# A change to a kernel

A Trainium2 kernel in raw Bass. Each change is traced through the code before it is run; then its result is given, and at the end why.

## The inputs

From the reference program:

~~~python
kernel_name = 'mk_xattn_ffn_d1_seqx_r4_9196b7'
~~~

The reference program's inputs, by name, type and shape:

~~~text
x: float32 [4, 512, 512]
ctx_1024: float32 [4, 512, 256]
L0_xattn_in_proj_w: float32 [512, 256]
L0_xattn_conv_w: float32 [512, 1, 4]
L0_xattn_conv_b: float32 [512]
L0_xattn_x_proj_w: float32 [48, 512]
L0_xattn_dt_proj_w: float32 [512, 16]
L0_xattn_dt_proj_b: float32 [512]
L0_xattn_A_log: float32 [512, 16]
L0_xattn_D: float32 [512]
L0_ffn_gate_w: float32 [16, 512]
L0_ffn_w_gate_up: float32 [16, 512, 704]
L0_ffn_w_down: float32 [16, 352, 512]
L0_ffn_shared_gate_up: float32 [512, 1408]
L0_ffn_shared_down: float32 [704, 512]
~~~

## The kernel

This version passes the check below. Parts that the changes do not touch are left out, as marked.

~~~python
import concourse.bass as bass
from concourse import mybir
from contextlib import ExitStack
F32 = mybir.dt.float32
I32 = mybir.dt.int32
U32 = mybir.dt.uint32
F32R = mybir.dt.float32r
ALU = mybir.AluOpType
ACT = mybir.ActivationFunctionType
AX = mybir.AxisListType
P = 128
B, L = 4, 512
DM, H = 256, 512
DT, NE = H // P, 16
NS, RK = 16, 16
NX = RK + 1 + 2 * NS
I = 352
IT = [(0, 128), (128, 128), (256, 96)]
KH = H // P
T = B * L
NT = T // P
TB = L // P
K = 2
UNITS = T * K // P + NE - 1
SPARE = 2 * P
EPS = 1e-5
GRP = 4
NG = NS // GRP
STEPS = DT * NS
RING_H, RING_G, RING_P = 3, 6, 2
POOL_N = (1, 5, 9, 13)
DVE_N = tuple(n for n in range(NS) if n not in POOL_N)
ORDER = (0, 2, 3, 1, 4, 6, 7, 5, 8, 10, 11, 9, 12, 14, 15, 13)
NV, NP = len(DVE_N), len(POOL_N)
SKIP_AT, DU_AT = 8, 2
EXPS_AT, SOFT_AT, LOGS_AT, GAP_AT, CLEAR_AT = (3, 4, 5, 6), 7, 8, (11, 12, 13, 14), 10
RSTD_AFTER = 1
BEYOND = 2240
SWISH_AFTER = 0
SPLIT = 10
PE_AT = (3, 3, 4, 4, 5, 5, 6, 6, 7, 7, 8, 8, 9, 9, 9, 10, 10)
LATE_AT = (0, 0, 0, 1, 1, 2, 2, 3, 3, 5, 5, 6, 6, 6, 6, 6, 6)
XN_TURN_AT = (12, 9)
MOMENTS_AT, VARIANCE_AT, OFFSET_AT = 0, (10, 1), (13, 4)
GATE_AT, HT_AT, XN_AT, XNT_AT = (6, 8), 2, (14, 10), (15, 15)
TAKE_AT, LOGITS_AT, GATED_AT, HIDDEN_AT, STATS_AT, ADD_AT = 2, 5, 4, (9, 13), (8, 1), 15
def last_in_bank(k):
    if k >= RING_H:
        return k - RING_H
    return max(m for m in range(STEPS) if m % RING_H == k) - STEPS
def by_vector(n):
    return sum(m < n for m in DVE_N)
def by_pool(n):
    return sum(m < n for m in POOL_N)
def program(nc, x, ctxT, inT, convw, convb, xpT, dtT, dtb, alog, dskip, gateT, wgu, wdn, sgu, sdn, out):
    bc_d = nc.dram_tensor("bc_scratch", [B, 2 * NS, L], F32, kind="Internal").ap()
    u_d = nc.dram_tensor("u_scratch", [B, P, DT, L], F32, kind="Internal").ap()
    dt_d = nc.dram_tensor("dt_scratch", [B, P, DT, L], F32, kind="Internal").ap()
    sz_d = nc.dram_tensor("silu_z_scratch", [B, P, DT, L], F32, kind="Internal").ap()
    x1_d = nc.dram_tensor("x1_scratch", [T, H], F32, kind="Internal").ap()
    xn_d = nc.dram_tensor("xn_scratch", [T + SPARE, H], F32, kind="Internal").ap()
    def batch_rows(t, b):
        return t[bass.ds(b * L, L), :].rearrange("(t p) h -> p t h", p=P)
    with ExitStack() as stack:
        def sb(name, shape, dt=F32):
            return stack.enter_context(nc.sbuf_tensor(name, shape, dt))
        def sem(name):
            return stack.enter_context(nc.semaphore(name))
        bank = [stack.enter_context(nc.psum_tensor(f"bank{i}", [P, 512], F32)) for i in range(8)]
        XIN, XDB, DTP = bank[0:2], bank[2], bank[4:8]
        SZT = ((bank[3], bank[3], bank[2], bank[3]), (bank[3], bank[2], bank[3], bank[2]))
        HS, Y, GU, YO, TP = bank[0:3], bank[3], bank[4:6], bank[6], bank[7]
        G, U = GU
        LG = YO[:, 0:NE]
        RANK, TOT, TABLE = bank[0], bank[3], bank[7]
        TX, TH, ROUNDED = bank[3], bank[7], bank[0:3]
# ... lines 77 to 80 left out
        part = sb("part", [P, 1])
        zero = sb("zero", [P, 1])
        c_conv = sb("c_conv", [P, DT, 4])
        c_convb = sb("c_convb", [P, DT])
# ... lines 85 to 93 left out
        def psb(name, shape, dt=F32):
            return pre.enter_context(nc.sbuf_tensor(name, shape, dt))
# ... lines 96 to 117 left out
        dbu = scan.enter_context(nc.sbuf_tensor("dbu", [P, NS, L], F32))
        gs = scan.enter_context(nc.sbuf_tensor("gs", [P, RING_G, L], F32))
# ... lines 120 to 128 left out
        sb("e_end", [P, (NS + RING_G) * L - 4 * 3 * H - 9 * H - 3 * P])
        xt = sb("xt", [P, TB, H])
        f_st = sb("f_st", [P, TB, 6])
        f_mv = sb("f_mv", [P, TB, 2])
        f_ve = sb("f_ve", [P, TB])
        f_rs = sb("f_rs", [P, TB])
        f_nm = sb("f_nm", [P, TB])
        f_xn = sb("f_xn", [P, 2, H])
        f_xnT = sb("f_xnT", [P, TB, H])
        f_sg = sb("f_sg", [P, 2, I])
# ... lines 139 to 142 left out
        def msb(name, shape, dt=F32):
            return slots.enter_context(nc.sbuf_tensor(name, shape, dt))
# ... lines 145 to 154 left out
        e_gu1 = raw.enter_context(nc.sbuf_tensor("e_gu1", [P, KH, 2 * I], F32))
# ... lines 156 to 193 left out
        bcs = both.enter_context(nc.sbuf_tensor("bcs", [P, 2, NS, L], F32))
# ... lines 195 to 209 left out
        names = """in_loaded conv_loaded const_loaded weights_loaded ctx_loaded z0_loaded z1_loaded consts_made tables_made
            xin_ready acc_ready conv_done u_ready u_stored xd_ready xd_copied bc_stored
            dtp_ready abs_done e_ready sum_ready wm_ready ln_ready gap_ready dt_ready dt_stored
            z_var z_rstd z_norm z_turned sz_ready sz_stored a_exp a_ready pool_step tap_done zstat_done dummy_ready
            u0_loaded u1_loaded d0_loaded d1_loaded x0_loaded x1_loaded s0_loaded s1_loaded
            b0_loaded b1_loaded b2_loaded b3_loaded c0_loaded c1_loaded c2_loaded c3_loaded
            w_ready dbu_ready exp_done scan_done g_ready gp_ready du_ready ymm_done y_taken x1_ready x1_stored
            xt0_loaded xt1_loaded xt2_loaded xt3_loaded var_ready rstd_ready norm_ready xn_ready xn0_stored xn1_stored xnT_ready xnT_copied lg_ready lg_copied
            gate_ready up_ready sg_ready raised swish_ready h_ready hT_ready hT_copied down_ready down_added out_stored
            trash_stored rt_max rt_exp rt_mask rt_rank rt_oh rt_table tables_ready
            gu0_loaded gu1_loaded gate_split gu_split dn_loaded dn_split rounded_done lo_done xT_split e_taken hT_split gidx_ready w_copied
            gx0_loaded gx1_loaded ex_ready exT_copied eg_ready eu_ready esg_ready eh_ready ehT_ready ehT_copied
            ey_ready ey_taken scattered tstat_done route_step idx_step waits_passed""".split()
        s = {n: sem(n) for n in names}
        (in_loaded, conv_loaded, const_loaded, weights_loaded, ctx_loaded, z0_loaded, z1_loaded, consts_made, tables_made,
         xin_ready, acc_ready, conv_done, u_ready, u_stored, xd_ready, xd_copied, bc_stored,
         dtp_ready, abs_done, e_ready, sum_ready, wm_ready, ln_ready, gap_ready, dt_ready, dt_stored,
         z_var, z_rstd, z_norm, z_turned, sz_ready, sz_stored, a_exp, a_ready, pool_step, tap_done, zstat_done,
         dummy_ready) = [s[n] for n in names[:38]]
        z_loaded = [z0_loaded, z1_loaded]
        u_loaded = [s["u0_loaded"], s["u1_loaded"]]
        d_loaded = [s["d0_loaded"], s["d1_loaded"]]
# ... lines 232 to 235 left out
        at = names.index("w_ready")
# ... lines 237 to 241 left out
        xt_loaded = [xt0_loaded, xt1_loaded, xt2_loaded, xt3_loaded]
        xn_stored = [xn0_stored, xn1_stored]
        gu_loaded, gate_split, gu_split, dn_loaded, dn_split = (s["gu0_loaded"], s["gu1_loaded"]), s["gate_split"], s["gu_split"], s["dn_loaded"], s["dn_split"]
        rounded_done, lo_done, xT_split, eu_taken, hT_split = s["rounded_done"], s["lo_done"], s["xT_split"], s["e_taken"], s["hT_split"]
        gx_loaded = [s["gx0_loaded"], s["gx1_loaded"]]
        (gidx_ready, w_copied) = s["gidx_ready"], s["w_copied"]
        at = names.index("ex_ready")
        (ex_ready, exT_copied, eg_ready, eu_ready, esg_ready, eh_ready, ehT_ready, ehT_copied,
         ey_ready, ey_taken, scattered, tstat_done, route_step, idx_step, waits_passed) = [s[n] for n in names[at:at + 15]]
        block = stack.enter_context(nc.Block())
        def held(eng):
            eng.sem_inc(waits_passed)
        def from_one(eng, count):
            eng.sem_inc(count, 1)
        def wait(eng, sem_, count):
            if count > 0:
                eng.wait_ge(sem_, count)
        @block.sync
        def _(sp):
            for count in (out_stored, xn0_stored, xn1_stored):
                from_one(sp, count)
            def load_ctx(b):
                wait(sp, xin_ready, (b - 1) * DT)
                sp.dma_start(p_ctx[b % 2][:], ctxT[b:b + 1].rearrange("a (t p) l -> p (a t) l", p=P)).then_inc(ctx_loaded, 16)
            def load_x(b):
                wait(sp, z_turned, (b - 1) * TB)
                sp.dma_start(p_x[b % 2][:], batch_rows(x, b)).then_inc(z_loaded[b % 2], 16)
            def dt_store(b):
                sp.wait_ge(dt_ready, b * DT + DT)
                sp.dma_start(dt_d[b:b + 1].rearrange("a p t l -> p (a t) l"), p_dt[:]).then_inc(dt_stored, 16)
            def sz_store(b):
                sp.wait_ge(sz_ready, b * TB + TB)
                sp.dma_start(sz_d[b:b + 1].rearrange("a p t l -> p (a t) l"), p_sz[:]).then_inc(sz_stored, 16)
            def u_store(b):
                sp.wait_ge(u_ready, b * DT + DT)
                sp.dma_start(u_d[b:b + 1].rearrange("a p t l -> p (a t) l"), p_u[:]).then_inc(u_stored, 16)
            def bc_store(b):
                sp.wait_ge(xd_copied, b + 1)
                sp.dma_start(bc_d[b:b + 1].rearrange("a n l -> (a n) l"), p_xd[RK + 1:NX, :]).then_inc(bc_stored, 16)
            def load_bc(b, g, which):
                dst, row, done = ((Bs, 0, b_loaded), (Cs, NS, c_loaded))[which]
                src = bc_d[bass.ds(b, 1), row + g * GRP:row + (g + 1) * GRP, :].rearrange("a n l -> a (n l)")
                sp.dma_start(dst[:, g * GRP:(g + 1) * GRP, :].rearrange("p n l -> p (n l)"),
                             src.to_broadcast([P, GRP * L])).then_inc(done[g], 16)
            def load_dtu(b, q):
                par = q % 2
                sp.dma_start(m_dt[:, par, :], dt_d[bass.ds(b, 1), :, q, :].rearrange("a p l -> p (a l)")).then_inc(d_loaded[par], 16)
                sp.dma_start(m_u[:, par, :], u_d[bass.ds(b, 1), :, q, :].rearrange("a p l -> p (a l)")).then_inc(u_loaded[par], 16)
            def load_xsz(b, q):
                par = q % 2
                sp.dma_start(m_x[:, par], batch_rows(x, b)[:, :, q * P:(q + 1) * P]).then_inc(x_loaded[par], 16)
                sp.dma_start(m_szT[:, par, :], sz_d[bass.ds(b, 1), :, q, :].rearrange("a p l -> p (a l)")).then_inc(s_loaded[par], 16)
# ... lines 294 to 346 left out
            def x1_store(b, q, i):
                sp.wait_ge(x1_ready, i + 1)
                held(sp)
                sp.dma_start(batch_rows(x1_d, b)[:, :, q * P:(q + 1) * P], m_x[:, q % 2]).then_inc(x1_stored, 16)
            def xt_load(j, jb):
                sp.wait_ge(x1_stored, jb * 16 * DT + 16 * DT)
                sp.dma_start(xt[:, j[1], :], x1_d[bass.ds(j[0] * P, P), :]).then_inc(xt_loaded[j[1]], 16)
            def xn_store(j):
                sp.wait_ge(xn_ready, j[0] + 1)
                sp.dma_start(xn_d[bass.ds(j[0] * P + SPARE, P), :], f_xn[:, j[1] % 2, :]).then_inc(xn_stored[j[1] % 2], 16)
            def out_store(f):
                sp.wait_ge(down_added, 1 + f[0] + 1)
                sp.dma_start(out[bass.ds(f[0] * P, P), :], xt[:, (f[1] + 2) % 4, :]).then_inc(out_stored, 16)
            def slot(b, q, rows, last=False):
                i = b * DT + q
                later = not (isinstance(b, int) and b == 0 and q == 0)
# ... lines 363 to 378 left out
                if more:
                    sp.wait_ge(x1_stored, i * 16)
                    held(sp)
                    load_xsz(nb, nq)
                if rows:
                    sp.wait_ge(out_stored, 1 + j[0] * 16)
                    held(sp)
# ... lines 386 to 407 left out
            for stored in (u_stored, bc_stored, dt_stored, sz_stored):
                sp.wait_ge(stored, 16 * B)
            slot(0, 3, False)
            with sp.Fori(1, B - 1) as b:
# ... lines 412 to 415 left out
            def load_gu(e, ring):
                sp.dma_start(e_gu[ring][:], wgu[bass.ds(e, 1)].rearrange("a (t p) n -> p (a t) n", p=P)).then_inc(gu_loaded[ring], 16)
            def load_dn(e):
                sp.dma_start(e_dn[:, 0:2, :], wdn[bass.ds(e, 1), 0:2 * P, :].rearrange("a (t p) n -> p (a t) n", p=P)).then_inc(dn_loaded, 16)
                sp.dma_start(e_dn[0:IT[2][1], 2, :], wdn[bass.ds(e, 1), 2 * P:I, :].rearrange("a p n -> (a p) n")).then_inc(dn_loaded, 16)
# ... lines 421 to 439 left out
            def next_expert(e, ring):
                if not (isinstance(e, int) and e == 1):
                    sp.wait_ge(gu_split, e - 1)
                    held(sp)
                load_gu(e, ring)
                sp.wait_ge(dn_split, e)
                held(sp)
                load_dn(e)
# ... lines 448 to 450 left out
            with sp.Fori(1, NE // 2) as r:
                for ring in range(2):
                    next_expert(r * 2 + ring, ring)
            sp.wait_ge(scattered, 16 * UNITS)
            sp.wait_ge(out_stored, 1 + 16 * (NT + 2))
            sp.wait_ge(trash_stored, 16 * (SPARE // P))
        @block.tensor
        def _(pe):
# ... lines 459 to 462 left out
            def x_in(b, q):
                if q == 0:
                    pe.wait_ge(ctx_loaded, b * 16 + 16)
                wait(pe, conv_done, b * DT + q - 1)
                for t in range(2):
                    last = mm(XIN[q % 2][:], p_in[:, t, q * P:(q + 1) * P], p_ctx[b % 2][:, t, :], start=t == 0, stop=t == 1)
                last.then_inc(xin_ready, 1)
            def z_turn(b, q):
                pe.wait_ge(z_norm, b * TB + q + 1)
                final = b == B - 1
                if q == 0:
                    wait(pe, sz_ready, b * TB)
                elif q == (1 if final else 2):
                    pe.wait_ge(xd_copied, b + (not final))
                else:
                    pe.wait_ge(sz_ready, b * TB + ((0, 1, 0, 2), (0, 0, 1, 2))[final][q])
                for t in range(TB):
                    last = nc.tensor.transpose(SZT[final][q][:, t * P:(t + 1) * P], p_x[b % 2][:, q, t * P:(t + 1) * P], ident[:])
                last.then_inc(z_turned, 1)
            def x_dbl(b):
                wait(pe, sz_ready, b * TB + TB * (b == B - 1))
                for q in range(DT):
                    pe.wait_ge(u_ready, b * DT + q + 1)
                    last = mm(XDB[0:NX, :], p_xp[:, q, :], p_u[:, q, :], start=q == 0, stop=q == DT - 1)
                last.then_inc(xd_ready, 1)
            def dt_in(b, q):
                pe.wait_ge(xd_copied, b + 1)
                wait(pe, dt_ready, (b - 1) * DT + q + 1)
                mm(DTP[q][:], p_dtw[:, q * P:(q + 1) * P], p_xd[0:RK + 1, :], start=True, stop=True).then_inc(dtp_ready, 1)
# ... lines 492 to 517 left out
            def add_turned(tile, first, final):
                for t in range(TB):
                    last = mm(Y[:, t * P:(t + 1) * P], tile[:, t * P:(t + 1) * P], ident[:], is_transpose=True,
                              start=first and t == 0, stop=final and t == TB - 1)
                return last
# ... lines 523 to 536 left out
            def xn_turn(j, x1_count):
                pe.wait_ge(xn_ready, j[0] + 1)
                pe.wait_ge(x1_ready, x1_count)
                pe.wait_ge(xnT_copied, 1 + j[0])
                for t in range(KH):
                    last = nc.tensor.transpose(TP[:, t * P:(t + 1) * P], f_xn[:, j[1] % 2, t * P:(t + 1) * P], ident[:])
                last.then_inc(xnT_ready, 1)
            def router(f, copied, added):
                pe.wait_ge(xnT_copied, 1 + copied)
                pe.wait_ge(down_added, 1 + added)
                pe.wait_ge(lg_copied, 1 + f[0])
                for t in range(KH):
                    last = mm(LG, f_xnT[:, (f[1] + 3) % 4, t * P:(t + 1) * P], c_gate[:, t, :], start=t == 0, stop=t == KH - 1)
                last.then_inc(lg_ready, 1)
            def shared(f, routed, residual=False):
                at = (f[1] + 2) % 4
                lhs = [f_xnT[:, at, t * P:(t + 1) * P] for t in range(KH)]
                def rows_in(c, half):
                    dst, off, done = GU[c], half * 2 * I + c * I, (gate_ready, up_ready)[half]
                    def piece(ts):
                        if ts[0] == 0 and half == 0:
                            if not (isinstance(f[0], int) and f[0] == 0):
                                pe.wait_ge(hT_copied, 2 * f[0] + c)
                            if not (isinstance(f[0], int) and f[0] == 0):
                                pe.wait_ge(xnT_copied, f[0])
                        elif ts[0] == 0:
                            pe.wait_ge(sg_ready, 2 * f[0] + c + 1)
                        for t in ts:
                            last = mm(dst[:, 0:I], lhs[t], ws_gu[:, t, off:off + I], start=t == 0, stop=t == KH - 1)
                        if ts[-1] == KH - 1:
                            last.then_inc(done, 1)
                    return [lambda: piece([0, 1]), lambda: piece([2, 3])]
                def turn(c):
                    pe.wait_ge(h_ready, 1 + 2 * f[0] + c + 1)
                    for t, (r, n) in enumerate(IT):
                        last = nc.tensor.transpose(GU[c][0:n, t * P:(t + 1) * P], f_h[:, c, r:r + n], ident[:])
                    last.then_inc(hT_ready, 1)
# ... lines 574 to 586 left out
                return (rows_in(0, 0) + rows_in(1, 0) + rows_in(0, 1) + rows_in(1, 1) + [lambda: turn(0), lambda: turn(1)]
                        + [lambda c=c, t=t: down(c, t) for c in range(2) for t in range(3)])
            def slot(b, q, rows):
                i = b * DT + q
                late, early = [], []
# ... lines 592 to 616 left out
            def whole(f, routed):
                for piece in shared(f, routed):
                    piece()
# ... lines 620 to 642 left out
            def x_turn(k, par, loads):
                pe.wait_ge(gx_loaded[par], loads)
                pe.wait_ge(exT_copied, k)
                for t in range(KH):
                    last = nc.tensor.transpose(TX[:, t * P:(t + 1) * P], e_x[:, par, t * P:(t + 1) * P], ident[:])
                last.then_inc(ex_ready, 1)
            def expert_of(k):
                e = pe.value_load(t_expi[0:1, bass.ds(k, 1)], min_val=0, max_val=NE - 1)
                return e, e % 2
            def in_parts(dst, lhs, rhs, first, final):
                (a_hi, a_lo), (w_hi, w_lo) = lhs, rhs
                mm(dst, a_hi, w_hi, start=first, stop=False)
                mm(dst, a_hi, w_lo, start=False, stop=False)
                return mm(dst, a_lo, w_hi, start=False, stop=final)
            def up(k, par, half, e, ring):
                if half == 0:
                    pe.wait_ge(xT_split, k + 1)
                pe.wait_ge((gate_split, gu_split)[half], e + 1)
                dst, done, free = ((G, eg_ready, esg_ready), (U, eu_ready, eu_taken))[half]
                pe.wait_ge(free, k)
                for t in range(KH):
                    w = [a[:, bass.ds(ring, 1), t, half * I:(half + 1) * I].rearrange("p a n -> p (a n)") for a in (e_gu_hi, e_gu_lo)]
                    rows = [a[:, par, t * P:(t + 1) * P] for a in (e_xT_hi, e_xT_lo)]
                    last = in_parts(dst[:, 0:I], rows, w, t == 0, t == KH - 1)
                last.then_inc(done, 1)
            def h_turn(k):
                pe.wait_ge(eh_ready, k + 1)
                pe.wait_ge(ehT_copied, k)
                for t in range(3):
                    last = nc.tensor.transpose(TH[:, t * P:(t + 1) * P], e_h[:, t * P:(t + 1) * P], ident[:])
                last.then_inc(ehT_ready, 1)
            def down(k, e, ring):
                pe.wait_ge(hT_split, k + 1)
                pe.wait_ge(dn_split, e + 1)
                pe.wait_ge(ey_taken, 1 + k)
                for t in range(3):
                    n = IT[t][1]
                    w = [a[0:n, bass.ds(ring, 1), t, :].rearrange("p a n -> p (a n)") for a in (e_dn_hi, e_dn_lo)]
                    last = in_parts(YO[:], [a[0:n, t, :] for a in (e_hT_hi, e_hT_lo)], w, t == 0, t == 2)
                last.then_inc(ey_ready, 1)
            rest = shared((NT + 1, 1), NT + 1)
            for piece in rest[:SPLIT - 2]:
# ... lines 685 to 715 left out
        def _(act):
# ... lines 717 to 720 left out
            def conv_first(b, q):
                act.wait_ge(xin_ready, b * DT + q + 1)
                f(p_acc[:, q, :], XIN[q % 2][:], ACT.Identity, scale=c_conv[:, q, 3:4], bias=c_convb[:, q:q + 1]).then_inc(acc_ready, 1)
            def conv_again(b, q):
                act.wait_ge(u_ready, (b - 1) * DT + q + 1)
                conv_first(b, q)
            def silu_u(b):
                wait(act, u_stored, b * 16)
                for q in range(DT):
                    act.wait_ge(conv_done, b * DT + q + 1)
                    f(p_u[:, q, :], p_acc[:, q, :], ACT.Silu).then_inc(u_ready, 1)
            def silu_z(b, q):
                if q == 0:
                    wait(act, sz_stored, b * 16)
                act.wait_ge(z_turned, b * TB + q + 1)
                f(p_sz[:, q, :], SZT[b == B - 1][q][:], ACT.Silu).then_inc(sz_ready, 1)
            def xd_copy(b):
                act.wait_ge(xd_ready, b + 1)
                wait(act, bc_stored, b * 16)
                f(p_xd[:], XDB[0:NX, :], ACT.Identity, bias=ident[0:NX, RK:RK + 1]).then_inc(xd_copied, 1)
            def exps(b, q):
                act.wait_ge(dtp_ready, b * DT + q + 1)
                wait(act, gap_ready, (b - 1) * DT + q + 1)
                f(p_e[:, q, :], DTP[q][:], ACT.Abs).then_inc(abs_done, 1)
                act.wait_ge(abs_done, b * DT + q + 1)
                f(p_e[:, q, :], p_e[:, q, :], ACT.Exp, scale=-1.0).then_inc(e_ready, 1)
            def logs(b):
                for q in range(DT):
                    act.wait_ge(wm_ready, b * DT + q + 1)
                    f(p_e[:, q, :], DTP[q][:], ACT.Ln, bias=1.0).then_inc(ln_ready, 1)
            for q in range(DT):
                conv_first(0, q)
# ... lines 753 to 774 left out
            def decay(b, q, n):
# ... lines 776 to 784 left out
                if n == 0:
                    act.wait_ge(d_loaded[q % 2], b * 32 + (q // 2) * 16 + 16)
                f(HS[k % RING_H][:], m_dt[:, q % 2, :], ACT.Exp, scale=c_a[:, q, n:n + 1]).then_inc(exp_done, 1)
            def skip(b, q):
                i = b * DT + q
                act.wait_ge(u_loaded[q % 2], b * 32 + (q // 2) * 16 + 16)
                if not (isinstance(i, int) and i == 0):
                    act.wait_ge(ymm_done, (i - 1) * NS + SKIP_AT + 1)
                f(m_du[:], m_u[:, q % 2, :], ACT.Identity, scale=c_d[:, q:q + 1], bias=zero[:]).then_inc(du_ready, 1)
            def gate(fx, c):
                act.wait_ge(gate_ready, 2 * fx[0] + c + 1)
                act.wait_ge(h_ready, 1 + 2 * fx[0])
                f(f_sg[:, c, :], GU[c][:, 0:I], ACT.Tanh, scale=0.5)
                f(f_g[:, c, :], GU[c][:, 0:I], ACT.Copy, scale=0.5).then_inc(sg_ready, 1)
                act.wait_ge(sg_ready, 2 * fx[0] + c + 1)
                f(f_sg[:, c, :], f_sg[:, c, :], ACT.Identity, bias=1.0).then_inc(raised, 1)
            def hT_copy(fx, c):
                act.wait_ge(hT_ready, 1 + 2 * fx[0] + c + 1)
                act.wait_ge(down_ready, 1 + fx[0])
                f(f_hT[:, c, 0:2, :], GU[c][:, 0:2 * P].rearrange("p (t j) -> p t j", t=2), ACT.Copy)
                f(f_hT[0:96, c, 2, :], GU[c][0:96, 2 * P:3 * P], ACT.Copy).then_inc(hT_copied, 1)
            def xn(j, stored):
                act.wait_ge(norm_ready, j[0] + 1)
                act.wait_ge(xn_stored[j[1] % 2], 1 + stored)
                act.wait_ge(xnT_ready, 1 + j[0] - (isinstance(j[0], int) and j[0] > 0))
                f(f_xn[:, j[1] % 2, :], xt[:, j[1], :], ACT.Identity, scale=f_rs[:, j[1]:j[1] + 1], bias=f_nm[:, j[1]:j[1] + 1]).then_inc(xn_ready, 1)
            def moments(j, jb, stored):
                at, unit = j[1], H ** -0.5
                act.wait_ge(xt_loaded[at], jb * 16 + 16)
                act.wait_ge(xn_stored[at % 2], 1 + stored)
                act.wait_ge(xnT_ready, 1 + j[0] - 1)
                f(f_xn[:, at % 2, :], xt[:, at, :], ACT.Identity, scale=-unit / H, bias=zero[:], accum_out=f_nm[:, at:at + 1]).then_inc(tstat_done, 1)
                act.wait_ge(tstat_done, j[0] * 2 + 1)
                held(act)
                f(f_xn[:, at % 2, :], xt[:, at, :], ACT.Square, scale=unit, bias=f_nm[:, at:at + 1], accum_out=f_ve[:, at:at + 1]).then_inc(tstat_done, 1)
            def xnT_copy(j, past):
                act.wait_ge(xnT_ready, 1 + j[0] + 1)
                act.wait_ge(down_ready, 1 + past)
                f(f_xnT[:, j[1], :], TP[:], ACT.Copy).then_inc(xnT_copied, 1)
            def lg_copy(fx):
                act.wait_ge(lg_ready, fx[0] + 1)
                f(logits[:, bass.ds(fx[0], 1), :].rearrange("p a e -> p (a e)"), LG, ACT.Copy).then_inc(lg_copied, 1)
            def row_out(fx):
                act.wait_ge(down_ready, 1 + fx[0] + 1)
                f(xt[:, (fx[1] + 2) % 4, :], YO[:], ACT.Copy).then_inc(down_added, 1)
            def slot(b, q, rows):
                j = ((b - 1) * DT + q, q)
                first = isinstance(b, int) and b == 0 and q == 0
                for n in range(NS):
                    decay(b, q, n)
                    if first and n == 1:
                        xd_copy(B - 1)
                    if first and n in EXPS_AT:
                        exps(B - 1, EXPS_AT.index(n))
                    if first and n == LOGS_AT:
                        logs(B - 1)
                    if rows and q and n == MOMENTS_AT:
                        moments(j, b - 1, ((b - 1) * 2 + q // 2) * 16)
                    if rows and n == ADD_AT:
                        row_out(j)
                    if rows and n == LOGITS_AT:
                        lg_copy(j)
                    if n == DU_AT:
                        skip(b, q)
                    if rows and n == HT_AT:
                        hT_copy(j, 0)
                        hT_copy(j, 1)
                    if n in GATE_AT:
                        c = GATE_AT.index(n)
                        if rows:
                            gate((j[0] + 1, (q + 1) % TB), c)
                        elif q == DT - 1:
                            gate((0, 0), c)
                    if rows and n == XN_AT[q > 0]:
                        xn(j, ((b - 1) * 2 + q // 2) * 16)
                    if rows and n == XNT_AT[q > 0]:
                        xnT_copy(j, j[0])
            for q in range(DT):
# ... lines 863 to 867 left out
            def whole(fx):
                gate(fx, 0)
                gate(fx, 1)
                hT_copy(fx, 0)
                hT_copy(fx, 1)
# ... lines 873 to 875 left out
            def xn_of(q):
                xn((first + q, q), ((first + q) // 2) * 16)
            def xnT_of(q):
                xnT_copy((first + q, q), first + q - 1)
# ... lines 880 to 903 left out
            def x_copy(k, par):
                act.wait_ge(ex_ready, k + 1)
                if k:
                    act.wait_ge(xT_split, k)
                if k > 1:
                    act.wait_ge(eu_ready, 1 + k - 1)
                f(e_xT[:], TX[:], ACT.Copy)
                f(e_xT_hi[:, par, :], TX[:], ACT.Copy).then_inc(exT_copied, 1)
            def gate_of(k):
                act.wait_ge(eg_ready, k + 1)
                if k:
                    act.wait_ge(eh_ready, k)
                f(e_sg[:], G[:, 0:I], ACT.Silu).then_inc(esg_ready, 1)
            def up_of(k):
                act.wait_ge(eu_ready, 1 + k + 1)
                f(e_u[:], U[:, 0:I], ACT.Copy).then_inc(eu_taken, 1)
            def h_copy(k):
                act.wait_ge(ehT_ready, k + 1)
                if k:
                    act.wait_ge(hT_split, k)
                act.wait_ge(ey_ready, 1 + k)
                src = TH[:, 0:3 * P].rearrange("p (t j) -> p t j", j=P)
                f(e_hT[:], src, ACT.Copy)
                f(e_hT_hi[:], src, ACT.Copy).then_inc(ehT_copied, 1)
            def weigh(k, par):
                act.wait_ge(ey_ready, 1 + k + 1)
                if k > 1:
                    act.wait_ge(scattered, (k - 1) * 16)
                f(e_y[:, par, :], YO[:], ACT.Identity, scale=t_w[:, k:k + 1], bias=zero[:]).then_inc(ey_taken, 1)
            def step(k, par):
                if k < UNITS - 1:
                    x_copy(k + 1, 1 - par)
                gate_of(k)
                if k > 1:
                    weigh(k - 2, par)
                if k:
                    h_copy(k - 1)
                up_of(k)
# ... lines 942 to 951 left out
        def _(pool):
# ... lines 953 to 956 left out
            g.memset(upper[:], 1.0).then_inc(pool_step, 1)
            g.memset(zero[:], 0.0).then_inc(consts_made, 1)
            g.memset(p_xp[:, :, RK:RK + 1], 0.0).then_inc(consts_made, 1)
            pool.wait_ge(pool_step, 2)
# ... lines 961 to 967 left out
            def normalise(b):
                pool.wait_ge(z_var, b + 1)
                g.tensor_tensor(p_rs[:], p_ve[:], halves[:], ALU.pow).then_inc(z_rstd, 1)
                pool.wait_ge(z_rstd, b + 1)
                for q in range(TB):
                    row = p_x[b % 2][:, q, :]
                    g.tensor_scalar(row, row, p_mv[:, q, 0:1], p_rs[:, q:q + 1], ALU.subtract, ALU.mult).then_inc(z_norm, 1)
            for b in range(B):
                normalise(b)
            def slot(b, q, rows):
                i = b * DT + q
                pool.wait_ge(u_loaded[q % 2], b * 32 + (q // 2) * 16 + 16)
# ... lines 980 to 984 left out
                for gr in range(NG):
                    if isinstance(i, int) and i == 0:
                        for done, count in (((xin_ready, B * DT),), ((u_ready, B * DT),), ((u_stored, 16 * B), (xd_ready, B)), ((sz_stored, 16 * B),))[gr]:
                            pool.wait_ge(done, count)
                    else:
                        times_c(*((b, q - 1) if q else (b - 1, DT - 1)), POOL_N[gr])
# ... lines 991 to 1002 left out
            def times_c(b, q, n):
                i, at = b * DT + q, by_pool(n)
                pool.wait_ge(scan_done, i * NS + n + 1)
                pool.wait_ge(c_loaded[n // GRP], b * 16 + 16)
                if not (isinstance(i, int) and i == 0 and at < RING_P):
                    j, m = (i, POOL_N[at - RING_P]) if at >= RING_P else (i - 1, POOL_N[at - RING_P + NP])
                    pool.wait_ge(ymm_done, j * NS + ORDER.index(m) + 1)
                g.tensor_tensor(g_p[:, at % RING_P, :], h_p[:, at % RING_P, :], Cs[:, n, :], ALU.mult).then_inc(gp_ready, 1)
            def swish(f):
                for c in range(2):
                    pool.wait_ge(raised, 2 * f[0] + c + 1)
                    g.tensor_tensor(f_sg[:, c, :], f_sg[:, c, :], f_g[:, c, :], ALU.mult).then_inc(swish_ready, 1)
            def rstd(j):
                pool.wait_ge(var_ready, j[0] + 1)
                at = j[1]
                g.tensor_tensor(f_rs[:, at:at + 1], f_ve[:, at:at + 1], halves[:, 0:1], ALU.pow).then_inc(rstd_ready, 1)
            for q in range(DT):
                slot(0, q, False)
# ... lines 1021 to 1038 left out
            def gather(k):
                par = k % 2
                if k > 1:
                    pool.wait_ge(ex_ready, k - 1)
                    pool.wait_ge(gx_loaded[par], k // 2 * 16)
                pool.indirect_dma_start(e_x[:, par, :], None, xn_d, bass.IndirectOffsetOnAxis(ap=t_tok[:, k:k + 1], axis=0)).then_inc(gx_loaded[par], 16)
            def split_rows(k):
                par = k % 2
                pool.wait_ge(exT_copied, k + 1)
                g.tensor_tensor(e_xT_lo[:, par, :], e_xT[:], e_xT_hi[:, par, :].bitcast(F32), ALU.subtract).then_inc(xT_split, 1)
            def hidden_of(k):
                pool.wait_ge(esg_ready, k + 1)
                pool.wait_ge(eu_taken, k + 1)
                if k:
                    pool.wait_ge(ehT_ready, k)
                g.tensor_tensor(e_h[:, 0:I], e_sg[:], e_u[:], ALU.mult).then_inc(eh_ready, 1)
            def split_hidden(k):
                pool.wait_ge(ehT_copied, k + 1)
                g.tensor_tensor(e_hT_lo[:], e_hT[:], e_hT_hi[:].bitcast(F32), ALU.subtract).then_inc(hT_split, 1)
            def scatter(k):
                if k:
                    pool.wait_ge(scattered, k * 16)
                pool.wait_ge(ey_taken, 1 + k + 1)
                pool.indirect_dma_start(out, bass.IndirectOffsetOnAxis(ap=t_tok[:, k:k + 1], axis=0), e_y[:, k % 2, :], None,
                                        compute_op=ALU.add).then_inc(scattered, 16)
            gather(0)
            gather(1)
# ... lines 1066 to 1081 left out
            scatter(UNITS - 1)
            pool.wait_ge(scattered, 16 * UNITS)
        @block.vector
        def _(dve):
            v = nc.vector
            for count in (h_ready, down_added, ey_taken):
                from_one(dve, count)
            dve.wait_ge(conv_loaded, 16 * 2)
            def z_stats(b):
                dve.wait_ge(z_loaded[b % 2], b // 2 * 16 + 16)
                for t in range(TB):
                    last = v.bn_stats(p_st[:, t, :], p_x[b % 2][:, t, :])
                last.then_inc(zstat_done, 1)
                dve.wait_ge(zstat_done, b * 2 + 1)
                wait(dve, z_norm, b * TB)
                for t in range(TB):
                    last = v.bn_aggr(p_mv[:, t, :], p_st[:, t, :])
                last.then_inc(zstat_done, 1)
                dve.wait_ge(zstat_done, b * 2 + 2)
                v.tensor_scalar(p_ve[:], p_mv[:, :, 0:2][:, :, 1], EPS, None, ALU.add).then_inc(z_var, 1)
            def taps(b, q):
                dve.wait_ge(acc_ready, b * DT + q + 1)
                for back in range(1, 4):
                    if back > 1:
                        dve.wait_ge(tap_done, (b * DT + q) * 2 + back - 1)
                    a = p_acc[:, q, back:L]
                    ins = v.scalar_tensor_tensor(a, XIN[q % 2][:, 0:L - back], c_conv[:, q, 3 - back:4 - back], a, ALU.mult, ALU.add)
                    ins.then_inc(tap_done if back < 3 else conv_done, 1)
            def soft(b, q):
                dve.wait_ge(e_ready, b * DT + q + 1)
                wait(dve, dt_stored, b * 16)
                v.scalar_tensor_tensor(p_dt[:, q, :], DTP[q][:], 0.0, p_e[:, q, :], ALU.max, ALU.add).then_inc(sum_ready, 1)
                dve.wait_ge(sum_ready, b * DT + q + 1)
                v.tensor_scalar(DTP[q][:], p_e[:, q, :], 1.0, 1.0, ALU.add, ALU.subtract).then_inc(wm_ready, 1)
            def gap(b, q):
                dve.wait_ge(ln_ready, b * DT + q + 1)
                v.tensor_tensor(DTP[q][:], p_e[:, q, :], DTP[q][:], ALU.subtract).then_inc(gap_ready, 1)
            def total(b, q):
                dve.wait_ge(gap_ready, b * DT + q + 1)
                v.scalar_tensor_tensor(p_dt[:, q, :], DTP[q][:], 0.0, p_dt[:, q, :], ALU.min, ALU.add).then_inc(dt_ready, 1)
# ... lines 1122 to 1158 left out
            def times_c(b, q, n):
                k, i, at = q * NS + n, b * DT + q, by_vector(n)
                dve.wait_ge(scan_done, b * STEPS + k + 1)
                if n % GRP == 0:
                    dve.wait_ge(c_loaded[n // GRP], b * 16 + 16)
                if isinstance(i, int) and i == 0 and at < RING_G:
                    dve.wait_ge(z_turned, TB * (B - 1))
                    dve.wait_ge(dtp_ready, DT * (B if at >= RING_G - 2 else B - 1))
                else:
                    j, m = (i, DVE_N[at - RING_G]) if at >= RING_G else (i - 1, DVE_N[at - RING_G + NV])
                    dve.wait_ge(ymm_done, j * NS + ORDER.index(m) + 1)
                v.tensor_tensor(gs[:, (q * NV + at) % RING_G, :], HS[k % RING_H][:], Cs[:, n, :], ALU.mult).then_inc(g_ready, 1)
            def take_y(b, i, q, copied):
                dve.wait_ge(ymm_done, (i + 1) * NS)
                dve.wait_ge(xnT_copied, 1 + copied)
                dve.wait_ge(s_loaded[q % 2], b * 32 + (q // 2) * 16 + 16)
                v.tensor_tensor(TP[:], Y[:], m_szT[:, q % 2, :], ALU.mult).then_inc(y_taken, 1)
            def gated(b, i, q):
                par = q % 2
                dve.wait_ge(y_taken, i + 1)
                dve.wait_ge(x_loaded[par], b * 32 + (q // 2) * 16 + 16)
                v.tensor_tensor(m_x[:, par], m_x[:, par], TP[:].rearrange("p (t j) -> p t j", t=TB), ALU.add).then_inc(x1_ready, 1)
            def stats(j, jb):
                at = j[1]
                dve.wait_ge(xt_loaded[at], jb * 16 + 16)
                v.bn_stats(f_st[:, at, :], xt[:, at, :]).then_inc(tstat_done, 1)
            def spread(j):
                at = j[1]
                dve.wait_ge(tstat_done, j[0] * 2 + 1)
                held(dve)
                v.bn_aggr(f_mv[:, at, :], f_st[:, at, :]).then_inc(tstat_done, 1)
            def variance(j, plain):
                at = j[1]
                dve.wait_ge(tstat_done, j[0] * 2 + 2)
                v.tensor_scalar(f_ve[:, at:at + 1], plain, EPS, None, ALU.add).then_inc(var_ready, 1)
            def offset(j, mean, unit):
                at = j[1]
                dve.wait_ge(rstd_ready, j[0] + 1)
                held(dve)
                v.tensor_scalar(f_nm[:, at:at + 1], mean, f_rs[:, at:at + 1], unit, ALU.mult, ALU.mult).then_inc(norm_ready, 1)
            def row_stats(j):
                stats(j, B - 1)
                spread(j)
                variance(j, f_mv[:, j[1], 1:2])
            def row_offset(j):
                offset(j, f_mv[:, j[1], 0:1], -1.0)
            def hidden(f, c):
                dve.wait_ge(swish_ready, 2 * f[0] + c + 1)
                dve.wait_ge(up_ready, 2 * f[0] + c + 1)
                dve.wait_ge(hT_ready, 1 + 2 * f[0])
                v.tensor_tensor(f_h[:, c, :], f_sg[:, c, :], GU[c][:, 0:I], ALU.mult).then_inc(h_ready, 1)
            def add_shared(f):
                dve.wait_ge(down_ready, 1 + f[0] + 1)
                row = xt[:, (f[1] + 2) % 4, :]
                v.tensor_tensor(row, row, YO[:], ALU.add).then_inc(down_added, 1)
            def clear():
                dve.wait_ge(dt_stored, 16 * B)
                dve.wait_ge(bc_stored, 16 * B)
                v.memset(xt[:, 2:4, :], 0.0)
                v.memset(f_xnT[:, 2:4, :], 0.0).then_inc(dummy_ready, 1)
            def slot(b, q, rows):
# ... lines 1220 to 1222 left out
                for n in range(NS):
# ... lines 1224 to 1236 left out
                    if n == TAKE_AT and later:
                        take_y(*((b, i - 1, q - 1) if q else (b - 1, i - 1, DT - 1)), i - DT if rows else 0)
                    if n == GATED_AT and later:
                        gated(*((b, i - 1, q - 1) if q else (b - 1, i - 1, DT - 1)))
                    for c in range(2):
                        if n == HIDDEN_AT[c]:
                            if rows:
                                hidden((j[0] + 1, (q + 1) % TB), c)
                            elif q == DT - 1:
                                hidden((0, 0), c)
                    if rows and q == 0:
                        if n == STATS_AT[0]:
                            stats(j, b - 1)
                        if n == STATS_AT[0] + 1:
                            spread(j)
                        if n == VARIANCE_AT[0]:
                            variance(j, f_mv[:, 0, 1:2])
                        if n == OFFSET_AT[0]:
                            row_offset(j)
                    elif rows:
                        if n == VARIANCE_AT[1]:
                            variance(j, f_ve[:, q:q + 1])
                        if n == OFFSET_AT[1]:
                            offset(j, f_nm[:, q:q + 1], H ** 0.5)
                times_c(b, q, NS - 1)
            for q in range(DT):
                slot(0, q, False)
            with dve.Fori(1, B) as b:
                for q in range(DT):
                    slot(b, q, True)
            take_y(B - 1, B * DT - 1, DT - 1, NT - TB)
            gated(B - 1, B * DT - 1, DT - 1)
            def whole(f):
                for c in range(2):
                    hidden(f, c)
                add_shared(f)
            first = NT - TB
            PIECES = 2 * KH + 3
            def split(e, ring, end, stages=(0, 1, 2)):
                gate, up = [[(P, t, half * I, I) for t in range(KH)] for half in range(2)]
                dn = [(n, t, 0, H) for t, (r, n) in enumerate(IT)]
                for stage, at, raw, hi, lo, loaded, used, done, pieces in (
                        (0, 0, e_gu[ring], e_gu_hi, e_gu_lo, gu_loaded[ring], eu_ready, gate_split, gate),
                        (1, KH, e_gu[ring], e_gu_hi, e_gu_lo, gu_loaded[ring], eu_ready, gu_split, up),
                        (2, 2 * KH, e_dn, e_dn_hi, e_dn_lo, None, ey_ready, dn_split, dn)):
                    if stage not in stages:
                        continue
                    def rounded(j):
                        n, t, c, w = pieces[j]
                        if at + j > 2:
                            dve.wait_ge(lo_done, e * PIECES + at + j - 2)
                        v.tensor_copy(ROUNDED[(at + j) % 3][0:n, 0:w].bitcast(F32R), raw[0:n, t, c:c + w]).then_inc(rounded_done, 1)
                    def parts(j):
                        n, t, c, w = pieces[j]
                        hi_part = ROUNDED[(at + j) % 3]
                        dve.wait_ge(rounded_done, e * PIECES + at + j + 1)
                        v.tensor_copy(hi[0:n, ring, t, c:c + w], hi_part[0:n, 0:w].bitcast(F32R))
                        v.tensor_tensor(lo[0:n, ring, t, c:c + w], raw[0:n, t, c:c + w], hi_part[0:n, 0:w], ALU.subtract).then_inc(lo_done, 1)
                    if loaded is None:
                        dve.wait_ge(dn_loaded, (e + 1) * 32)
                    else:
                        dve.wait_ge(loaded, (e - ring) * 8 + 16)
                    rounded(0)
                    if end is not None:
                        dve.wait_ge(used, 1 + end)
                    for j in range(len(pieces)):
                        if j + 1 < len(pieces):
                            rounded(j + 1)
                        parts(j)
                    dve.wait_ge(lo_done, e * PIECES + at + len(pieces))
                    dve.sem_inc(done, 1)
            add_shared((first, 0))
            for q in range(TB - 1):
                row_stats((first + q, q))
            for q in range(TB - 1):
                row_offset((first + q, q))
            for c in range(2):
                hidden((first + 1, 1), c)
            split(0, 0, None, (0,))
            add_shared((first + 1, 1))
            split(0, 0, None, (1,))
            row_stats((NT - 1, TB - 1))
            row_offset((NT - 1, TB - 1))
            whole((first + 2, 2))
            done = [0]
            def link(ins):
                done[0] += 1
                ins.then_inc(route_step, 1)
                dve.wait_ge(route_step, done[0])
            dve.wait_ge(lg_copied, 1 + NT + 1)
            lg = logits[:, 1:NT + 1, :]
# ... lines 1328 to 1399 left out
            v.tensor_copy(t_w[:, UNITS:UNITS + 1], part[:]).then_inc(tables_ready, 1)
            split(0, 0, None, (2,))
            for c in range(2):
                hidden((NT + 1, 1), c)
            split(1, 1, None, (0, 1))
            add_shared((NT + 1, 1))
            split(1, 1, None, (2,))
            with dve.Fori(1, NE // 2) as r:
                for ring in range(2):
                    e = r * 2 + ring
                    end = dve.value_load(t_end[0:1, bass.ds(e - 2, 1)], min_val=0, max_val=UNITS)
                    split(e, ring, end)
_INS = ["x", "ctxT", "inT", "convw", "convb", "xpT", "dtT", "dtb", "alog", "dskip", "gateT", "wgu", "wdn", "sgu", "sdn"]
def kernel(x, ctx_1024, L0_xattn_in_proj_w, L0_xattn_conv_w, L0_xattn_conv_b, L0_xattn_x_proj_w, L0_xattn_dt_proj_w,
# ... lines 1414 to 1418 left out
    def by_channel(a):
        a = np.asarray(a)
        return a.reshape(DT, P, -1).transpose(1, 0, 2)
# ... lines 1422 to 1432 left out
    for name in _INS:
        arrays[f"in_{name}"] = np.ascontiguousarray(data[name])
        args.append(nc.dram_tensor(f"in_{name}", list(data[name].shape), F32, kind="ExternalInput").ap())
    out = nc.dram_tensor("out_rows", [T + SPARE, H], F32, kind="ExternalOutput").ap()
# ... lines 1437 to 1440 left out
~~~

## The check

Each version is built for the chip and then run in the instruction-level simulator with its race detector on. The run must end, and the outputs must be finite and agree with the reference within bounds. A version can fail by a data race, a semaphore race, a deadlock, NaN or inf, wrong values, a read of memory that it has not written, or a refusal by the build. The simulator fills memory that was never written with NaN and refuses most reads of bytes that still belong to an earlier tile.

## Change 1, to the kernel above

~~~diff
--- before.py
+++ after.py
@@ -41,7 +41,7 @@
 PE_AT = (3, 3, 4, 4, 5, 5, 6, 6, 7, 7, 8, 8, 9, 9, 9, 10, 10)
 LATE_AT = (0, 0, 0, 1, 1, 2, 2, 3, 3, 5, 5, 6, 6, 6, 6, 6, 6)
 XN_TURN_AT = (12, 9)
-MOMENTS_AT, VARIANCE_AT, OFFSET_AT = 0, (10, 1), (13, 4)
+MOMENTS_AT, VARIANCE_AT, OFFSET_AT = (11, 12), (10, 0), (13, 3)
 GATE_AT, HT_AT, XN_AT, XNT_AT = (6, 8), 2, (14, 10), (15, 15)
 TAKE_AT, LOGITS_AT, GATED_AT, HIDDEN_AT, STATS_AT, ADD_AT = 2, 5, 4, (9, 13), (8, 1), 15
 def last_in_bank(k):
@@ -808,15 +808,17 @@
                 act.wait_ge(xn_stored[j[1] % 2], 1 + stored)
                 act.wait_ge(xnT_ready, 1 + j[0] - (isinstance(j[0], int) and j[0] > 0))
                 f(f_xn[:, j[1] % 2, :], xt[:, j[1], :], ACT.Identity, scale=f_rs[:, j[1]:j[1] + 1], bias=f_nm[:, j[1]:j[1] + 1]).then_inc(xn_ready, 1)
-            def moments(j, jb, stored):
-                at, unit = j[1], H ** -0.5
+            def mean(j, jb, stored):
+                at = j[1]
                 act.wait_ge(xt_loaded[at], jb * 16 + 16)
                 act.wait_ge(xn_stored[at % 2], 1 + stored)
                 act.wait_ge(xnT_ready, 1 + j[0] - 1)
-                f(f_xn[:, at % 2, :], xt[:, at, :], ACT.Identity, scale=-unit / H, bias=zero[:], accum_out=f_nm[:, at:at + 1]).then_inc(tstat_done, 1)
+                f(f_xn[:, at % 2, :], xt[:, at, :], ACT.Identity, scale=-H ** -1.5, bias=zero[:], accum_out=f_nm[:, at:at + 1]).then_inc(tstat_done, 1)
+            def squares(j):
+                at = j[1]
                 act.wait_ge(tstat_done, j[0] * 2 + 1)
                 held(act)
-                f(f_xn[:, at % 2, :], xt[:, at, :], ACT.Square, scale=unit, bias=f_nm[:, at:at + 1], accum_out=f_ve[:, at:at + 1]).then_inc(tstat_done, 1)
+                f(f_xn[:, at % 2, :], xt[:, at, :], ACT.Square, scale=H ** -0.5, bias=f_nm[:, at:at + 1], accum_out=f_ve[:, at:at + 1]).then_inc(tstat_done, 1)
             def xnT_copy(j, past):
                 act.wait_ge(xnT_ready, 1 + j[0] + 1)
                 act.wait_ge(down_ready, 1 + past)
@@ -838,8 +840,10 @@
                         exps(B - 1, EXPS_AT.index(n))
                     if first and n == LOGS_AT:
                         logs(B - 1)
-                    if rows and q and n == MOMENTS_AT:
-                        moments(j, b - 1, ((b - 1) * 2 + q // 2) * 16)
+                    if rows and q < TB - 1 and n == MOMENTS_AT[0]:
+                        mean((j[0] + 1, q + 1), b - 1, ((b - 1) * 2 + (q + 1) // 2) * 16)
+                    if rows and q < TB - 1 and n == MOMENTS_AT[1]:
+                        squares((j[0] + 1, q + 1))
                     if rows and n == ADD_AT:
                         row_out(j)
                     if rows and n == LOGITS_AT:
~~~

### Trace

1. Hunks in order.
 - Hunk 1: `MOMENTS_AT` becomes (11, 12), `VARIANCE_AT` (10, 0), `OFFSET_AT` (13, 3). For q = 0 the vector engine keeps n = 10 and n = 13. For q > 0 it goes from 1 to 0 and from 4 to 3.
 - Hunk 2: `moments` is split into `mean` and `squares`. They touch `f_xn`, `xt`, `f_nm`, `f_ve` and `tstat_done`.
 - Hunk 3: slot q < 3 calls `mean` for tile j+1 at n = 11 and `squares` at n = 12, instead of tile j at n = 0 of its own slot.

2. Scale and operands. `-H ** -1.5` parses as -(512 ** -1.5), which equals the old `-unit / H`. The square's scale is unchanged. Both are ScalarE activations from SBUF to SBUF with a [P, 1] accumulator, as before, so nothing new needs to be legal. `mean` and `squares` are defined before `slot`. The vector `offset` has its own parameter named `mean`, in another function.

3. Which tiles are covered? Old: q = 1, 2, 3 in their own slots. New: slots 0, 1, 2 handle q+1 = 1, 2, 3. For b = 1: slot 0 does (1,1), slot 1 does (2,2), slot 2 does (3,3). `jb` = b-1 and `stored` = ((b-1)*2 + (q+1)//2)*16, giving 0, 16, 16 at b = 1, the same as the old values per tile. Coverage is complete.

4. Can `mean` overwrite an `f_xn` half still in use? In slot q the target half is (q+1)%2, last written by `xn(j-1)`. Its readers are the store and `xn_turn(j-1)`. The wait `act.wait_ge(xnT_ready, 1 + j[0] - 1)` with tile j0+1 gives 1 + j0, which after the initial one means tiles 0..j0-1 are turned. `xn_stored[at % 2]` with the count above covers the store of tile j0-1. `xn(j)`, at n = 14 or 10, writes the other half. These lines close it.

5. Columns. `f_nm` and `f_ve` column q+1 are written one slot earlier. Their last readers, `xn` and `rstd` of the same column, belong to the preceding batch and finished before that batch's `xn_ready`. `row_offset` for q = 0 writes column 0 only, so these do not collide.

6. Is `xt[:, q+1, :]` loaded by then? `mean` waits on `xt_loaded[at] >= jb*16+16`. The sync slot's placement of `xt_load` is left out. The printed wait `out_stored >= 1 + j[0]*16` in slot q means that store j0-1, which read `xt[(q+1)%4]`, is finished. That is what a load of tile q+1 inside slot q needs. Had the load been in slot q+1 behind that wait, it would need `row_out(j)` at n = 15, after `mean`, and would deadlock. The printed lines do not decide this. The old use at n = 0 of slot q+1 suggests the earlier load.

7. Counting on `tstat_done`: two increments per tile, one semaphore for both engines. The vector engine gives the two for q = 0 (`stats` at n = 8, `spread` at n = 9). ScalarE gives the two for q = 1, 2, 3. At b = 1, q = 0, j0 = 0:
 - `spread` waits 1.
 - `variance` at n = 10 waits 2, meaning stats plus spread.
 - `squares((1,1))` waits 3, which needs stats, spread and mean.

 Question: can `mean((1,1))` of ScalarE at n = 11 increment before `spread` has completed?

8. What orders ScalarE at n = 11 against the vector engine? `mean`'s own waits are `xt_loaded[1]`, `xn_stored[1]` and `xnT_ready >= 1`, and none concerns `spread`. The remaining link is the bank ring. `RING_H` = 3, so decay k = 11 reuses the bank of k = 8, last read by the vector `times_c(8)`. The exact wait in `decay` is left out. The trailing `times_c(b, q, NS - 1)` after the n loop shows that `times_c(n-1)` is issued in iteration n, so `times_c(8)` belongs to iteration 9. `spread` is also in iteration 9, in the printed tail after the left-out top lines where the scan and product belong. The link therefore reaches `stats` (iteration 8) but probably not `spread`.

9. Consequence. With stats done the count is 1. `mean` can make it 2, and `dve.wait_ge(tstat_done, j[0] * 2 + 2)` in `variance` is then satisfied without `spread`. The value read, `f_mv[:, 0, 1:2]`, is written by `spread` on the same engine. The Trainium skill's VectorE page says a same-engine read after write is not safe without a semaphore. Only timing protects it: decay 11 and a 512-element activation take longer than the short `bn_aggr`. The increment that meets the wait is still not fixed by any order.

10. How did the old placement avoid this? `moments` for q = 1 ran after decay k = 16. That needs the bank of k = 13, whose last vector use is in iteration 13 or later, after `spread` at 9 and the `variance` wait at 10. The move to n = 11 removes that margin.

11. The other slots. For q = 1, `variance(j)` waits 2*j0+2 at n = 0, met by `squares(j)` from slot 0, n = 12. `mean(j+1)` comes at n = 11, after `times_c(8)`, hence after that wait. The same holds for q = 2. For the next batch, `stats` at n = 8 follows `variance` of q = 3, which waited for `squares`, so counts are in order. `squares(j+1)` at n = 12 depends on `mean` just before it and, in slot 0, on `spread`, which needs nothing from ScalarE beyond work issued earlier, decays and the `gate` at n = 6 included. No cycle is visible there.

12. Weighing. Values, memory and space look sound. The open point in step 6 could be a hang but is less likely. The fault with support in the printed lines is in slot (b, 0): two engines increment `tstat_done` without order around the wait for 2*j0+2. The forecast is a semaphore race, with some chance of a pass if the left-out lines of `decay` or the vector slot order `spread` before decay 11.

Verdict before the run: it fails with a semaphore race (chance of passing: 33 in 100).

### Result

The version failed with a semaphore race.

~~~text
SemaphoreRace: DVE (I-7387) waits for semaphore $224 tstat_done >= 2, which can be met by DVE (I-7379) (incremented it to 2) and also by Activation (I-3793) (incremented it to 3): on hardware the wait may pass after either.
~~~

## Trying a fix

Steps 7 to 9 found this fault. The wait of 2 is the one in `variance` for tile 0; I-7379 is the increment of `spread`, and the Activation's I-3793, which took the count to 3, is `mean` for tile 1. `mean` has to be ordered after that wait, which `var_ready` proves passed.

~~~diff
--- before.py
+++ after.py
@@ -811,4 +811,5 @@
             def mean(j, jb, stored):
                 at = j[1]
+                act.wait_ge(var_ready, j[0])
                 act.wait_ge(xt_loaded[at], jb * 16 + 16)
                 act.wait_ge(xn_stored[at % 2], 1 + stored)
~~~

`variance` of the tile before brings `var_ready` to `j[0]` only after its own wait on `tstat_done`, so `mean` can no longer meet that wait. The new risk is a cycle in slot 0, where `mean` at n = 11 now waits for the vector engine's n = 10. That iteration likely needs decays only up to 10, issued earlier. A load that comes too late in the left-out lines could still show, but tile 1 ran. A pass is likely. Chance of passing: 84 in 100.

The patched version passed the check.

The pass confirms that the wait on `var_ready` closes the race without a deadlock in the simulator; it was not run on a chip. It cures the fault. "`mean` has to be ordered after that wait" is too narrow: after `spread` would also do. That iteration 10 needs decays only up to 10 was a guess at left-out lines. Given up is the overlap of tile 1's `mean` with tile 0's `spread` and `variance`.

## Why change 1 failed

An increment that a wait did not count, but that could meet it in place of a counted one, is safe only when it is ordered after the wait or after the increments counted; the message applies this rule.

In the passing kernel the ScalarE moments of tile 1 came after `xn` of tile 0. Its `act.wait_ge(norm_ready, j[0] + 1)` needs `row_offset`, which follows `variance` on the vector engine.

On a chip. Whether it reads a stale `f_mv` is unclear (not run). The Trainium skill's VectorE page says the pipeline drain does not make a same-engine read after write safe, but one intervening vector instruction removed the stale read. The lines that may stand between are left out.

The trace in hindsight. Steps 7 to 9 decided it and hold on the semaphore, the value 2 and both engines. Steps 8 and 10 rest on the left-out `decay` and the top of the vector slot. Step 10 also overlooked the printed protection: `xn` at n = 14 waits on `norm_ready`, which follows `variance`. Step 9 said "Only timing protects it" without weighing that an intervening vector instruction also removes a stale read; the left-out lines leave that open. The result settles step 8's doubt: no edge orders `spread` before `mean`. Step 6's possible hang did not appear: the patched version keeps the same `xt_loaded` wait in `mean`, changes no load, and ran to its end in the simulator.

To carry over. When work on one engine moves earlier in a software pipeline, recount every wait on a semaphore that another engine also increments, and find what formerly ordered the moved increment after that wait or after the increments it counts, here the wait on `norm_ready` in `xn`.
